# A change to a kernel

A Trainium2 kernel in raw Bass. Each change is traced through the code before it is run; then its result is given, and at the end why.

## The kernel

This version passes the check below.

~~~python
from contextlib import ExitStack
import concourse.bass as bass
from concourse import mybir
F32 = mybir.dt.float32
F32R = mybir.dt.float32r
F16 = mybir.dt.float16
I32 = mybir.dt.int32
ALU = mybir.AluOpType
ACT = mybir.ActivationFunctionType
P = 128
CHUNK = 256
TILES = CHUNK // P
QUAD = 32
ROWS_QUAD = P // 4
PAIRED = 2
OH_BUFS = 4
HOT_AHEAD = 2
ONE_HOT_MAX = 1000
def uniform_groups(features, most):
    groups = []
    for f in features:
        g = groups[-1] if groups else None
        if g and len(g) < most and (len(g) == 1 or f - g[-1] == g[-1] - g[-2]):
            g.append(f)
        else:
            groups.append([f])
    return groups
def stepped(group):
    step = group[1] - group[0] if len(group) > 1 else 1
    return slice(group[0], group[-1] + 1, step)
def build(nc, dense, ids, ids_t, tables, W1, b1, W2, b2, W3, scratch, out):
    B, D = dense.shape
    F = len(tables) + 1
    HID1, HID2 = W2.shape
    NPAIR = F * (F - 1) // 2
    CHUNKS = B // CHUNK
    KP = -(-NPAIR // P)
    KD = KP
    M1, M2 = HID1 // P, HID2 // P
    assert D == P and W1.shape[0] == D + NPAIR + D and F <= QUAD
    hot = [t for t, tab in enumerate(tables) if tab.shape[0] <= ONE_HOT_MAX]
    VOCAB = tables[hot[0]].shape[0]
    CK = -(-VOCAB // P)
    VP = VOCAB // CK
    assert all(tables[t].shape[0] == VP * CK for t in hot) and VOCAB <= 2048
    gathered = [t for t in range(len(tables)) if t not in hot]
    NGATH = len(gathered)
    slot_of = {t + 1: n for n, t in enumerate(gathered)}
    groups = uniform_groups([0] + [t + 1 for t in gathered], 4)
    NGRP = len(groups)
    units = [hot[n:n + PAIRED] for n in range(0, len(hot), PAIRED)]
    UNITS = len(units)
    STEPS = UNITS * CK
    GB = 4
    GBANKS = ROWS_QUAD // GB
    FM = F - 1
    ACT_QUADS, DVE_QUADS = (0, 1), (2, 3)
    reads = []
    base = 0
    for f in range(F - 1):
        g = f + 1
        while g < F:
            row = base + g - f - 1
            n = min(F - g, P - row % P)
            reads.append((f, g, n, row // P, row % P))
            g += n
        base += F - 1 - f
    NREAD = len(reads)
    places = [("turn", q) for q in range(NGRP)] + [("gram", kb) for kb in range(GBANKS)]
    mlp_products = ([(1, m, k) for m in range(M1) for k in range(KP + 1)]
                    + [(2, m, k) for m in range(M2) for k in range(M1)]
                    + [(3, 0, k) for k in range(M2)])
    MLP_GROUPS = M1 + M2 + 1
    SPLIT_AT = 3
    def mlp_at(tl, place):
        n, of = places.index(place) - SPLIT_AT - 1, len(places) - SPLIT_AT - 1
        total = len(mlp_products)
        return mlp_products[n * total // of:(n + 1) * total // of] if tl == TILES - 1 and n >= 0 else []
    def hot_at(tl, place, ahead=0):
        n, of = tl * len(places) + places.index(place), TILES * len(places)
        first = n * STEPS // of + ahead if n else 0
        return range(first, min((n + 1) * STEPS // of + ahead, STEPS))
    def slice_rows(k):
        return P if k == KD else min(P, NPAIR - k * P)
    def last_of_group(layer, k):
        return k == {1: KP, 2: M1 - 1, 3: M2 - 1}[layer]
    def group_index(layer, m):
        return m if layer == 1 else M1 + m if layer == 2 else M1 + M2
    with ExitStack() as ctx:
        def sb(name, shape, dt):
            return ctx.enter_context(nc.sbuf_tensor(name, shape, dt))
        def psum(name, shape):
            return ctx.enter_context(nc.psum_tensor(name, shape, F32))
        def sem(name):
            return ctx.enter_context(nc.semaphore(name))
        idx = sb("idx", [P, 4, len(tables)], I32)
        dense_in = sb("dense_in", [P, 4, D], F32)
        rows = sb("rows", [P, 2, NGATH, D], F32)
        turned = sb("turned", [P, 2, CHUNK, QUAD], F32)
        tab_hi = sb("tab_hi", [P, len(hot), CK, D], F32R)
        tab_lo = sb("tab_lo", [P, len(hot), CK, D], F32R)
        onehot = sb("onehot", [P, OH_BUFS, PAIRED, CHUNK], F32R)
        ids_f = sb("ids_f", [P, B], F16)
        pick = sb("pick", [P, len(hot), P], F16)
        row_no_i = sb("row_no_i", [P, CK], I32)
        row_no = sb("row_no", [P, CK], F32)
        ident = sb("ident", [P, P], F32)
        gram = sb("gram", [P, 2, FM, CHUNK // 4], F32)
        pairs = sb("pairs", [P, KP, CHUNK], F32)
        x_hi = sb("x_hi", [P, KP + 1, CHUNK], F32R)
        x_lo = sb("x_lo", [P, KP + 1, CHUNK], F32R)
        w1_hi = sb("w1_hi", [P, KP + 1, HID1], F32R)
        w1_lo = sb("w1_lo", [P, KP + 1, HID1], F32R)
        w2 = sb("w2", [P, M1, HID2], F32)
        w3 = sb("w3", [P, M2], F32)
        bias1 = sb("bias1", [P, M1], F32)
        bias2 = sb("bias2", [P, M2], F32)
        h1 = sb("h1", [P, M1, CHUNK], F32)
        h2 = sb("h2", [P, M2, CHUNK], F32)
        y = h1[0:1, 0, :]
        STAGES = 3
        stage = [gram[:].rearrange("p c g i -> p (c g i)")[0:VP, n * CK * D:(n + 1) * CK * D] for n in range(STAGES)]
        spare = turned[:, 1, :, :].rearrange("p b f -> p (b f)")
        W1_SIZE = (KP + 1) * HID1
        w1_in = spare[:, 0:W1_SIZE].rearrange("p (k n) -> p k n", k=KP + 1)
        w1_again = spare[:, W1_SIZE:W1_SIZE + HID1]
        ids_in = spare[0:len(tables), W1_SIZE + HID1:W1_SIZE + HID1 + B].bitcast(I32)
        ps_turn = [psum(f"ps_turn{n}", [P, 4, P]) for n in range(2)]
        ps_gram = [psum(f"ps_gram{n}", [P, 512]) for n in range(2)]
        ps_ids = psum("ps_ids", [P, PAIRED, CHUNK])
        ps_hot = psum("ps_hot", [P, PAIRED, CHUNK])
        ps_mlp = [psum(f"ps_mlp{n}", [P, 512]) for n in range(2)]
        idx_in = [sem(f"idx_in{n}") for n in range(4)]
        dense_up = [sem(f"dense_up{n}") for n in range(4)]
        gathers = [sem(f"gathers{n}") for n in range(4)]
        tiles_begun = sem("tiles_begun")
        ids_up = sem("ids_up")
        ids_ready = sem("ids_ready")
        stage_up = [sem(f"stage_up{n}") for n in range(STAGES)]
        hi_ready = sem("hi_ready")
        lo_ready = sem("lo_ready")
        w_up = sem("w_up")
        w1_added = sem("w1_added")
        w1_hi_ready = sem("w1_hi_ready")
        w1_ready = sem("w1_ready")
        x_hi_ready = sem("x_hi_ready")
        x_ready = sem("x_ready")
        const_ready = sem("const_ready")
        row_no_ready = sem("row_no_ready")
        pads_ready = sem("pads_ready")
        turn_ready = sem("turn_ready")
        turn_out = sem("turn_out")
        ids_spread = sem("ids_spread")
        hot_ready = sem("hot_ready")
        hot_used = sem("hot_used")
        look_out = sem("look_out")
        gram_ready = sem("gram_ready")
        gram_out_a = sem("gram_out_a")
        gram_out_v = sem("gram_out_v")
        gram_stored = sem("gram_stored")
        pairs_up = sem("pairs_up")
        mlp_ready = sem("mlp_ready")
        mlp_out = sem("mlp_out")
        y_stored = sem("y_stored")
        TURN0 = 2 * NGRP
        CONSTS = 4 + len(hot)
        MLP0 = MLP_GROUPS
        block_ = ctx.enter_context(nc.Block())
        def gram_src(kb, j):
            return ps_gram[kb % 2][j * QUAD:(j + 1) * QUAD, 0:GB * 4 * FM].rearrange(
                "f (i s g) -> f s i g", s=4, g=FM)[:, j, :, :]
        def gram_dst(par, tl, kb, j):
            at = tl * ROWS_QUAD + kb * GB
            return gram[j * QUAD:(j + 1) * QUAD, par, :, at:at + GB].rearrange("f g i -> f i g")
        full, rest = NPAIR // P, NPAIR % P
        def input_parts(to, par):
            parts = [(to[:, 0:full, :], pairs[:, 0:full, :])] if full else []
            if rest:
                parts.append((to[0:rest, full, :], pairs[0:rest, full, :]))
            parts.append((to[:, KD, :].rearrange("d (j l i) -> d j l i", j=4, l=TILES),
                          turned[:, par, :, 0].rearrange("d (l i j) -> d j l i", l=TILES, j=4)))
            return parts
        def weight_parts(*tensors):
            return [tuple(t[0:n, a:b, :] for t in tensors)
                    for n, a, b in ((P, 0, full), (rest, full, full + 1), (P, KD, KD + 1)) if n and b > a]
        LOOPS = (CHUNKS - 2) // 2
        EARLY_TURN = (UNITS // 2) * CK + CK // 2
        def both(p):
            return [(2 * p + 1, 1, p), (2 * p + 2, 0, p + 1)]
        @block_.sync
        def _(sp):
            def load_tile(row, tt):
                sp.dma_start(idx[:, tt, :], ids[bass.ds(row, P), :]).then_inc(idx_in[tt], 16)
                sp.dma_start(dense_in[:, tt, :], dense[bass.ds(row, P), :]).then_inc(dense_up[tt], 16)
            def chunk_step(c, par, nth, prefetch):
                if prefetch:
                    for tl in range(TILES):
                        sp.wait_ge(turn_ready, TURN0 + NGRP * (TILES * c + tl + 1))
                        load_tile((c + 2) * CHUNK + tl * P, TILES * par + tl)
                sp.wait_ge(gram_out_a, TILES * GBANKS * (c + 1) + 2)
                sp.wait_ge(gram_out_v, TILES * GBANKS * (c + 1) + 2)
                sp.dma_start(scratch[c], gram[:, par, :, :]).then_inc(gram_stored, 16)
                if not (isinstance(c, int) and c == 0):
                    sp.wait_ge(x_ready, c)
                sp.wait_ge(gram_stored, 16 * (c + 1))
                for f, g, n, k, r in reads:
                    src = scratch[c].rearrange("(j f) g i -> f g j i", f=QUAD)[f, g - 1:g - 1 + n]
                    dst = pairs[r:r + n, k, :].rearrange("r (j i) -> r j i", j=4)
                    sp.dma_start(dst, src).then_inc(pairs_up, 16)
            load_tile(0, 0)
            sp.dma_start(ids_in, ids_t).then_inc(ids_up, 16)
            for n, t in enumerate(hot):
                if n >= STAGES:
                    sp.wait_ge(lo_ready, n - STAGES + 1)
                sp.dma_start(stage[n % STAGES], tables[t].rearrange("(p c) d -> p (c d)", c=CK)).then_inc(
                    stage_up[n % STAGES], 16)
                if n < 3:
                    load_tile((n + 1) * P, n + 1)
            chunk_step(0, 0, 0, True)
            with sp.Fori(0, LOOPS - 1) as p:
                for c, par, nth in both(p):
                    chunk_step(c, par, nth, True)
            for c, par, nth in both(LOOPS - 1):
                chunk_step(c, par, nth, c + 2 < CHUNKS)
            chunk_step(CHUNKS - 1, 1, CHUNKS // 2 - 1, False)
            sp.wait_ge(y_stored, 16 * CHUNKS)
        @block_.gpsimd
        def _(pool):
            nc.gpsimd.memset(pick[:], 0.0).then_inc(const_ready, 1)
            nc.gpsimd.memset(ident[:], 0.0).then_inc(const_ready, 1)
            nc.gpsimd.iota(row_no_i[:], [[1, CK]], base=0, channel_multiplier=CK).then_inc(const_ready, 1)
            pool.wait_ge(const_ready, 3)
            for n, t in enumerate(hot):
                nc.gpsimd.affine_select(out=pick[:, n, :], in_=pick[:, n, :], compare_op=ALU.not_equal, fill=1.0,
                                        base=-t, pattern=[[0, P]], channel_multiplier=1).then_inc(const_ready, 1)
            nc.gpsimd.affine_select(out=ident[:], in_=ident[:], compare_op=ALU.not_equal, fill=1.0, base=0,
                                    pattern=[[-1, P]], channel_multiplier=1).then_inc(const_ready, 1)
            with pool.Fori(0, CHUNKS // 2) as p:
                for tt in range(4):
                    pool.wait_ge(idx_in[tt], 16 * (p + 1))
                    pool.wait_ge(turn_ready, NGRP * (4 * p + tt + 1))
                    pool.sem_inc(tiles_begun, 1)
                    for n, t in enumerate(gathered):
                        pool.indirect_dma_start(
                            rows[:, tt % 2, n, :], None, tables[t],
                            bass.IndirectOffsetOnAxis(ap=idx[:, tt, t:t + 1], axis=0)).then_inc(gathers[tt], 16)
        @block_.tensor
        def _(pe):
            def spread_ids(chunk, u):
                if u or not (isinstance(chunk, int) and chunk == 0):
                    pe.wait_ge(hot_ready, chunk * STEPS + u * CK)
                for n in range(len(units[u])):
                    last = nc.tensor.matmul(ps_ids[:, n, :], pick[:, u * PAIRED + n, :],
                                            ids_f[:, bass.ds(chunk * CHUNK, CHUNK)], start=True, stop=True)
                last.then_inc(ids_spread, 1)
            def hot_step(chunk, s, tables_new=False):
                u, step = divmod(s, CK)
                if s == 0:
                    spread_ids(chunk, 0)
                if step == 0:
                    if tables_new:
                        pe.wait_ge(lo_ready, u * PAIRED + len(units[u]))
                    pe.wait_ge(look_out, chunk * UNITS + u + 1)
                pe.wait_ge(hot_ready, chunk * STEPS + s + 1)
                for n in range(len(units[u])):
                    for part, tab in enumerate((tab_hi, tab_lo)):
                        last = nc.tensor.matmul(ps_hot[:, n, :], tab[0:VP, u * PAIRED + n, step, :],
                                                onehot[0:VP, s % OH_BUFS, n, :],
                                                start=(step == 0 and part == 0 and n == 0),
                                                stop=(step == CK - 1 and part == 1), skip_group_check=True)
                last.then_inc(hot_used, 1)
                if step == CK - 2 and u + 1 < UNITS:
                    spread_ids(chunk, u + 1)
            def mlp_product(c, layer, m, k):
                g = group_index(layer, m)
                ps = ps_mlp[g % 2][:, 0:CHUNK]
                if k == 0:
                    pe.wait_ge(mlp_out, MLP_GROUPS * c + max(g, 1))
                if layer == 1:
                    if m == 0 and k == 0:
                        pe.wait_ge(x_ready, c + 1)
                    r = slice_rows(k)
                    for n, (w, x) in enumerate(((w1_hi, x_hi), (w1_hi, x_lo), (w1_lo, x_hi))):
                        last = nc.tensor.matmul(ps, w[0:r, k, m * P:(m + 1) * P], x[0:r, k, :],
                                                start=k == 0 and n == 0, stop=k == KP and n == 2)
                elif layer == 2:
                    pe.wait_ge(mlp_out, MLP_GROUPS * c + k + 2)
                    last = nc.tensor.matmul(ps, w2[:, k, m * P:(m + 1) * P], h1[:, k, :],
                                            start=k == 0, stop=k == M1 - 1)
                else:
                    pe.wait_ge(mlp_out, MLP_GROUPS * c + M1 + k + 2)
                    last = nc.tensor.matmul(ps[0:1, :], w3[:, k:k + 1], h2[:, k, :],
                                            start=k == 0, stop=k == M2 - 1)
                if last_of_group(layer, k):
                    last.then_inc(mlp_ready, 1)
            def turn_tile(c, par, nth, tl, mlp, hot_next):
                tt = TILES * par + tl
                pe.wait_ge(dense_up[tt], 16 * (nth + 1))
                pe.wait_ge(gathers[tt], 16 * NGATH * (nth + 1))
                for q, group in enumerate(groups):
                    pe.wait_ge(turn_out, NGRP * (TILES * c + tl) + q + 1)
                    for n, f in enumerate(group):
                        src = rows[:, tl, slot_of[f], :] if f else dense_in[:, tt, :]
                        last = nc.tensor.transpose(ps_turn[(NGRP * tt + q) % 2][:, n, :], src, ident[:])
                    last.then_inc(turn_ready, 1)
                    beside(c, tl, ("turn", q), mlp, hot_next)
            def multiply_tile(c, par, tl, mlp, hot_next):
                pe.wait_ge(turn_out, NGRP * (TILES * c + tl + 1) + 2)
                pe.wait_ge(look_out, UNITS * (c + 1) + 1)
                for kb in range(GBANKS):
                    gram_bank(par, tl, kb, GBANKS * (TILES * c + tl) + kb)
                    beside(c, tl, ("gram", kb), mlp, hot_next)
            def beside(c, tl, place, mlp, hot_next):
                if hot_next:
                    for s in hot_at(tl, place):
                        hot_step(c + 1, s)
                if mlp:
                    for product in mlp_at(tl, place):
                        mlp_product(c - 1, *product)
            def chunk_step(c, par, nth, mlp=True, hot_next=True):
                for tl in range(TILES):
                    turn_tile(c, par, nth, tl, mlp, hot_next)
                    multiply_tile(c, par, tl, mlp, hot_next)
            def gram_bank(par, tl, kb, before):
                pe.wait_ge(gram_out_a, before + 1)
                pe.wait_ge(gram_out_v, before + 1)
                for i in range(GB):
                    at = tl * P + 4 * (kb * GB + i)
                    four = turned[:, par, at:at + 4, :]
                    last = nc.tensor.matmul(ps_gram[kb % 2][:, i * 4 * FM:(i + 1) * 4 * FM],
                                            four.rearrange("d b f -> d (b f)"), four[:, :, 1:F],
                                            start=True, stop=True)
                last.then_inc(gram_ready, 1)
            pe.sem_inc(turn_ready, TURN0)
            pe.sem_inc(mlp_ready, MLP0)
            pe.sem_inc(hot_used, OH_BUFS)
            pe.wait_ge(const_ready, CONSTS)
            pe.wait_ge(ids_ready, 1)
            for s in range(STEPS):
                hot_step(0, s, tables_new=True)
                if s == EARLY_TURN:
                    turn_tile(0, 0, 0, 0, False, False)
            pe.wait_ge(pads_ready, 2)
            for q in range(NGRP):
                beside(0, 0, ("turn", q), False, True)
            multiply_tile(0, 0, 0, False, True)
            turn_tile(0, 0, 0, 1, False, True)
            pe.wait_ge(pads_ready, 3)
            multiply_tile(0, 0, 1, False, True)
            pe.wait_ge(w1_ready, 1)
            with pe.Fori(0, LOOPS) as p:
                for c, par, nth in both(p):
                    chunk_step(c, par, nth)
            chunk_step(CHUNKS - 1, 1, CHUNKS // 2 - 1, hot_next=False)
            for product in mlp_products:
                mlp_product(CHUNKS - 1, *product)
        @block_.scalar
        def _(act):
            def take_turned(c, par, tl, q):
                group = groups[q]
                ps = ps_turn[(NGRP * (TILES * par + tl) + q) % 2]
                act.wait_ge(turn_ready, TURN0 + NGRP * (TILES * c + tl) + q + 1)
                dst = turned[:, par, tl * P:(tl + 1) * P, stepped(group)].rearrange("d b f -> d f b")
                nc.scalar.activation(dst, ps[:, 0:len(group), :], ACT.Copy).then_inc(turn_out, 1)
            def take_lookups(c, par, u):
                act.wait_ge(hot_used, OH_BUFS + c * STEPS + (u + 1) * CK)
                for n, t in enumerate(units[u]):
                    last = nc.scalar.activation(turned[:, par, :, t + 1], ps_hot[:, n, :], ACT.Copy)
                last.then_inc(look_out, 1)
            def take_gram(c, par, nth, tl, kb):
                act.wait_ge(gram_ready, GBANKS * (TILES * c + tl) + kb + 1)
                if tl == 0 and kb == 0 and not (isinstance(nth, int) and nth == 0):
                    act.wait_ge(gram_stored, 16 * (c - 1))
                for j in ACT_QUADS:
                    last = nc.scalar.activation(gram_dst(par, tl, kb, j), gram_src(kb, j), ACT.Copy)
                last.then_inc(gram_out_a, 1)
            def take_mlp(c, layer, m, k):
                if not last_of_group(layer, k):
                    return
                g = group_index(layer, m)
                ps = ps_mlp[g % 2][:, 0:CHUNK]
                act.wait_ge(mlp_ready, MLP0 + MLP_GROUPS * c + g + 1)
                if layer == 1:
                    if m == 0 and not (isinstance(c, int) and c == 0):
                        act.wait_ge(y_stored, 16 * c)
                    nc.scalar.activation(h1[:, m, :], ps[:], ACT.Relu, bias=bias1[:, m:m + 1]).then_inc(mlp_out, 1)
                elif layer == 2:
                    nc.scalar.activation(h2[:, m, :], ps[:], ACT.Relu, bias=bias2[:, m:m + 1]).then_inc(mlp_out, 1)
                else:
                    nc.scalar.activation(y.rearrange("o (l i j) -> o j l i", j=4, l=TILES),
                                         ps[0:1, :].rearrange("o (j l i) -> o j l i", j=4, l=TILES),
                                         ACT.Copy).then_inc(mlp_out, 1)
                    act.wait_ge(mlp_out, MLP_GROUPS * (c + 1) + 1)
                    act.dma_start(out[bass.ds(c * CHUNK, CHUNK), :].rearrange("b o -> o b"), y).then_inc(y_stored, 16)
            def split_input(c, par):
                act.wait_ge(pairs_up, 16 * NREAD * (c + 1))
                for to, of in input_parts(x_hi, par):
                    last = nc.scalar.activation(to, of, ACT.Copy)
                last.then_inc(x_hi_ready, 1)
            def turn_tile(c, par, tl, mlp, hot_next):
                for q in range(NGRP):
                    take_turned(c, par, tl, q)
                    if mlp and tl == TILES - 1 and q == SPLIT_AT:
                        split_input(c - 1, 1 - par)
                    beside(c, par, tl, ("turn", q), mlp, hot_next)
            def multiply_tile(c, par, nth, tl, mlp, hot_next):
                for kb in range(GBANKS):
                    take_gram(c, par, nth, tl, kb)
                    beside(c, par, tl, ("gram", kb), mlp, hot_next)
            def beside(c, par, tl, place, mlp, hot_next):
                if hot_next:
                    for s in hot_at(tl, place):
                        if s % CK == CK - 1:
                            take_lookups(c + 1, 1 - par, s // CK)
                if mlp:
                    for product in mlp_at(tl, place):
                        take_mlp(c - 1, *product)
            def chunk_step(c, par, nth, mlp=True, hot_next=True):
                for tl in range(TILES):
                    turn_tile(c, par, tl, mlp, hot_next)
                    multiply_tile(c, par, nth, tl, mlp, hot_next)
            act.sem_inc(turn_out, 2)
            act.sem_inc(look_out, 1)
            act.sem_inc(mlp_out, 1)
            act.sem_inc(gram_out_a, 2)
            act.dma_start(w1_in[:, KD, :], W1[0:D, :]).then_inc(w_up, 16)
            act.dma_start(w1_again, W1[D + NPAIR:, :]).then_inc(w_up, 16)
            for k in range(KP):
                act.dma_start(w1_in[0:slice_rows(k), k, :], W1[D + k * P:D + k * P + slice_rows(k), :]).then_inc(w_up, 16)
            act.dma_start(w2[:], W2.rearrange("(k p) n -> p k n", p=P)).then_inc(w_up, 16)
            with nc.allow_non_contiguous_dma(reason="a few columns of biases and of the last layer"):
                act.dma_start(w3[:], W3.rearrange("(k p) o -> p (k o)", p=P)).then_inc(w_up, 16)
                act.dma_start(bias1[:], b1.rearrange("(m p) -> p m", p=P)).then_inc(w_up, 16)
                act.dma_start(bias2[:], b2.rearrange("(m p) -> p m", p=P)).then_inc(w_up, 16)
            for s in range(STEPS):
                for n, t in enumerate(hot):
                    if s == max(n // PAIRED - 1, 0) * CK:
                        act.wait_ge(stage_up[n % STAGES], 16 * (n // STAGES + 1))
                        nc.scalar.activation(tab_hi[0:VP, n, :, :],
                                             stage[n % STAGES].rearrange("p (c d) -> p c d", c=CK),
                                             ACT.Copy).then_inc(hi_ready, 1)
                if s % CK == CK - 1:
                    take_lookups(0, 0, s // CK)
                if s == EARLY_TURN:
                    turn_tile(0, 0, 0, False, False)
            act.wait_ge(w1_added, 1)
            for to, of in weight_parts(w1_hi, w1_in):
                last = nc.scalar.activation(to, of, ACT.Copy)
            last.then_inc(w1_hi_ready, 1)
            act.wait_ge(w1_ready, 1)
            for q in range(NGRP):
                beside(0, 0, 0, ("turn", q), False, True)
            multiply_tile(0, 0, 0, 0, False, True)
            turn_tile(0, 0, 1, False, True)
            multiply_tile(0, 0, 0, 1, False, True)
            with act.Fori(0, LOOPS) as p:
                for c, par, nth in both(p):
                    chunk_step(c, par, nth)
            chunk_step(CHUNKS - 1, 1, CHUNKS // 2 - 1, hot_next=False)
            split_input(CHUNKS - 1, 1)
            for product in mlp_products:
                take_mlp(CHUNKS - 1, *product)
        @block_.vector
        def _(dve):
            def make_hot(chunk, s):
                u, step = divmod(s, CK)
                if step == 0:
                    dve.wait_ge(ids_spread, chunk * UNITS + u + 1)
                dve.wait_ge(hot_used, chunk * STEPS + s + 1)
                w = len(units[u])
                nc.vector.tensor_scalar(onehot[0:VP, s % OH_BUFS, 0:w, :], ps_ids[0:VP, 0:w, :],
                                        row_no[0:VP, step:step + 1], None, ALU.is_equal).then_inc(hot_ready, 1)
            def take_gram(c, par, nth, tl, kb):
                dve.wait_ge(gram_ready, GBANKS * (TILES * c + tl) + kb + 1)
                if tl == 0 and kb == 0 and not (isinstance(nth, int) and nth == 0):
                    dve.wait_ge(gram_stored, 16 * (c - 1))
                for j in DVE_QUADS:
                    last = nc.vector.tensor_copy(gram_dst(par, tl, kb, j), gram_src(kb, j))
                last.then_inc(gram_out_v, 1)
            def split_input(c, par):
                dve.wait_ge(x_hi_ready, c + 1)
                for (to, of), (hi, _) in zip(input_parts(x_lo, par), input_parts(x_hi[:].bitcast(F32), par)):
                    last = nc.vector.tensor_tensor(to, of, hi, ALU.subtract)
                last.then_inc(x_ready, 1)
            def chunk_step(c, par, nth, mlp=True, hot_next=True):
                for tl in range(TILES):
                    for place in places:
                        if mlp and tl == TILES - 1 and place == ("turn", SPLIT_AT):
                            split_input(c - 1, 1 - par)
                        if hot_next:
                            for s in hot_at(tl, place, HOT_AHEAD):
                                make_hot(c + 1, s)
                        if place[0] == "gram":
                            take_gram(c, par, nth, tl, place[1])
            dve.sem_inc(gram_out_v, 2)
            nc.vector.memset(ids_f[:].bitcast(F32), 0.0).then_inc(pads_ready, 1)
            dve.wait_ge(pads_ready, 1)
            dve.wait_ge(ids_up, 16)
            nc.vector.tensor_scalar(ids_f[0:len(tables), :], ids_in, 2047.0, None, ALU.min).then_inc(ids_ready, 1)
            nc.vector.memset(turned[:, 0, :, F:QUAD], 0.0).then_inc(pads_ready, 1)
            dve.wait_ge(const_ready, CONSTS)
            nc.vector.tensor_copy(row_no[:], row_no_i[:]).then_inc(row_no_ready, 1)
            dve.wait_ge(row_no_ready, 1)
            def low_part(n):
                dve.wait_ge(hi_ready, n + 1)
                nc.vector.tensor_tensor(tab_lo[0:VP, n, :, :], stage[n % STAGES].rearrange("p (c d) -> p c d", c=CK),
                                        tab_hi[0:VP, n, :, :].bitcast(F32), ALU.subtract).then_inc(lo_ready, 1)
            for s in range(STEPS):
                if s % CK == 0:
                    for n in range(len(units[s // CK])):
                        low_part(s // CK * PAIRED + n)
                make_hot(0, s)
            dve.wait_ge(w_up, 16 * (KP + 6))
            nc.vector.tensor_tensor(w1_in[:, KD, :], w1_in[:, KD, :], w1_again, ALU.add).then_inc(w1_added, 1)
            dve.wait_ge(w1_added, 1)
            dve.wait_ge(w1_hi_ready, 1)
            for to, of, hi in weight_parts(w1_lo, w1_in, w1_hi[:].bitcast(F32)):
                last = nc.vector.tensor_tensor(to, of, hi, ALU.subtract)
            last.then_inc(w1_ready, 1)
            dve.wait_ge(w1_ready, 1)
            nc.vector.memset(turned[:, 1, :, F:QUAD], 0.0).then_inc(pads_ready, 1)
            chunk_step(0, 0, 0, mlp=False)
            with dve.Fori(0, LOOPS) as p:
                for c, par, nth in both(p):
                    chunk_step(c, par, nth)
            chunk_step(CHUNKS - 1, 1, CHUNKS // 2 - 1, hot_next=False)
            split_input(CHUNKS - 1, 1)
_TABLES = [f"tbl_{n}" for n in range(26)]
_INS = ["r_dense_output", "ids", "W_top1", "b_top1", "W_top2", "b_top2", "W_top3"] + _TABLES
def kernel(**inputs):
    import numpy as _np
    import concourse.bacc as _bacc
    from concourse import mybir as _mybir
    from concourse.bass_utils import run_bass_kernel_spmd as _run
    nc = _bacc.Bacc("TRN2", target_bir_lowering=False, num_devices=1)
    arrays, aps = {}, {}
    given = {name: inputs[name] for name in _INS}
    given["ids_t"] = _np.asarray(inputs["ids"]).T
    for name, value in given.items():
        a = _np.ascontiguousarray(value)
        arrays[f"in_{name}"] = a
        aps[name] = nc.dram_tensor(f"in_{name}", a.shape, _mybir.dt.from_np(a.dtype), kind="ExternalInput").ap()
    rows, dt = aps["ids"].shape[0], _mybir.dt.float32
    out = nc.dram_tensor("out", (rows, 1), dt, kind="ExternalOutput").ap()
    features = len(_TABLES) + 1
    scratch = nc.dram_tensor("gram_scratch", (rows // CHUNK, P, features - 1, CHUNK // 4), dt, kind="Internal").ap()
    build(nc, aps["r_dense_output"], aps["ids"], aps["ids_t"], [aps[t] for t in _TABLES], aps["W_top1"],
          aps["b_top1"], aps["W_top2"], aps["b_top2"], aps["W_top3"], scratch, out)
    r = _run(nc, [arrays], core_ids=[0])
    return r.results[0]["out"]
~~~

## The check

Each version is built for the chip and then run in the instruction-level simulator with its race detector on. The run must end, and the outputs must be finite and agree with the reference within bounds. A version can fail by a data race, a semaphore race, a deadlock, NaN or inf, wrong values, a read of memory that it has not written, or a refusal by the build. The simulator fills memory that was never written with NaN and refuses most reads of bytes that still belong to an earlier tile. The race detector takes semaphore waits and drains, with what follows from them, as order. Queue order serves between TensorE's matmuls and transposes, except in the row-tile case below; on another engine it does not order a compute instruction's write after an earlier compute instruction's read, whatever the distance. It also counts as data races, when nothing orders them, two engines on one PSUM bank and 32-partition quadrant, reads included; two matmuls from different row tiles of one tiling mode into one bank and quadrant; and two Pool instructions in which different Q7 cores both read or both write the same 16 partitions, the cores being counted from each operand's start partition. A wait on an engine's compute instruction covers its earlier compute instructions. Most reads of SBUF or PSUM bytes last written under another tensor's name are refused, padding included.

## Change 1, to the kernel above

~~~diff
--- before.py
+++ after.py
@@ -15,7 +15,7 @@
 PAIRED = 2
 OH_BUFS = 4
 HOT_AHEAD = 2
-ONE_HOT_MAX = 1000
+HOT_TABLES = 7
 def uniform_groups(features, most):
     groups = []
     for f in features:
@@ -38,7 +38,7 @@
     KD = KP
     M1, M2 = HID1 // P, HID2 // P
     assert D == P and W1.shape[0] == D + NPAIR + D and F <= QUAD
-    hot = [t for t, tab in enumerate(tables) if tab.shape[0] <= ONE_HOT_MAX]
+    hot = sorted(sorted(range(len(tables)), key=lambda t: tables[t].shape[0])[:HOT_TABLES])
     VOCAB = tables[hot[0]].shape[0]
     CK = -(-VOCAB // P)
     VP = VOCAB // CK
@@ -120,11 +120,11 @@
         y = h1[0:1, 0, :]
         STAGES = 3
         stage = [gram[:].rearrange("p c g i -> p (c g i)")[0:VP, n * CK * D:(n + 1) * CK * D] for n in range(STAGES)]
-        spare = turned[:, 1, :, :].rearrange("p b f -> p (b f)")
-        W1_SIZE = (KP + 1) * HID1
-        w1_in = spare[:, 0:W1_SIZE].rearrange("p (k n) -> p k n", k=KP + 1)
-        w1_again = spare[:, W1_SIZE:W1_SIZE + HID1]
-        ids_in = spare[0:len(tables), W1_SIZE + HID1:W1_SIZE + HID1 + B].bitcast(I32)
+        ids_in = turned[0:len(tables), 1, :, :].rearrange("p b f -> p (b f)")[:, 0:B].bitcast(I32)
+        flat = [t[:].rearrange("p m n -> p (m n)") for t in (h1, h2, pairs)]
+        w1_dense, w1_again = flat[0][:, 0:HID1], flat[0][:, HID1:2 * HID1]
+        w1_in = [flat[1][:, 0:HID1], flat[2][:, 0:HID1], flat[0][:, HID1:2 * HID1]]
+        assert KP == len(w1_in)
         ps_turn = [psum(f"ps_turn{n}", [P, 4, P]) for n in range(2)]
         ps_gram = [psum(f"ps_gram{n}", [P, 512]) for n in range(2)]
         ps_ids = psum("ps_ids", [P, PAIRED, CHUNK])
@@ -140,6 +140,8 @@
         hi_ready = sem("hi_ready")
         lo_ready = sem("lo_ready")
         w_up = sem("w_up")
+        w1_dense_up = sem("w1_dense_up")
+        w1_up = [sem(f"w1_up{k}") for k in range(KP)]
         w1_added = sem("w1_added")
         w1_hi_ready = sem("w1_hi_ready")
         w1_ready = sem("w1_ready")
@@ -180,19 +182,23 @@
             parts.append((to[:, KD, :].rearrange("d (j l i) -> d j l i", j=4, l=TILES),
                           turned[:, par, :, 0].rearrange("d (l i j) -> d j l i", l=TILES, j=4)))
             return parts
-        def weight_parts(*tensors):
-            return [tuple(t[0:n, a:b, :] for t in tensors)
-                    for n, a, b in ((P, 0, full), (rest, full, full + 1), (P, KD, KD + 1)) if n and b > a]
+        w1_slices = [(KD, w1_dense)] + list(enumerate(w1_in))
         LOOPS = (CHUNKS - 2) // 2
         EARLY_TURN = (UNITS // 2) * CK + CK // 2
         def both(p):
             return [(2 * p + 1, 1, p), (2 * p + 2, 0, p + 1)]
+        last_reads = ([r for n, r in enumerate(reads) if n % 3 != 2], reads[2::3])
+        def read_pairs(eng, c, read):
+            f, g, n, k, row = read
+            src = scratch[c].rearrange("(j f) g i -> f g j i", f=QUAD)[f, g - 1:g - 1 + n]
+            dst = pairs[row:row + n, k, :].rearrange("r (j i) -> r j i", j=4)
+            eng.dma_start(dst, src).then_inc(pairs_up, 16)
         @block_.sync
         def _(sp):
             def load_tile(row, tt):
                 sp.dma_start(idx[:, tt, :], ids[bass.ds(row, P), :]).then_inc(idx_in[tt], 16)
                 sp.dma_start(dense_in[:, tt, :], dense[bass.ds(row, P), :]).then_inc(dense_up[tt], 16)
-            def chunk_step(c, par, nth, prefetch):
+            def chunk_step(c, par, nth, prefetch, shared=None):
                 if prefetch:
                     for tl in range(TILES):
                         sp.wait_ge(turn_ready, TURN0 + NGRP * (TILES * c + tl + 1))
@@ -203,12 +209,10 @@
                 if not (isinstance(c, int) and c == 0):
                     sp.wait_ge(x_ready, c)
                 sp.wait_ge(gram_stored, 16 * (c + 1))
-                for f, g, n, k, r in reads:
-                    src = scratch[c].rearrange("(j f) g i -> f g j i", f=QUAD)[f, g - 1:g - 1 + n]
-                    dst = pairs[r:r + n, k, :].rearrange("r (j i) -> r j i", j=4)
-                    sp.dma_start(dst, src).then_inc(pairs_up, 16)
+                for read in reads if shared is None else shared[0]:
+                    read_pairs(sp, c, read)
+            sp.dma_start(ids_in, ids_t).then_inc(ids_up, 16)
             load_tile(0, 0)
-            sp.dma_start(ids_in, ids_t).then_inc(ids_up, 16)
             for n, t in enumerate(hot):
                 if n >= STAGES:
                     sp.wait_ge(lo_ready, n - STAGES + 1)
@@ -222,7 +226,7 @@
                     chunk_step(c, par, nth, True)
             for c, par, nth in both(LOOPS - 1):
                 chunk_step(c, par, nth, c + 2 < CHUNKS)
-            chunk_step(CHUNKS - 1, 1, CHUNKS // 2 - 1, False)
+            chunk_step(CHUNKS - 1, 1, CHUNKS // 2 - 1, False, last_reads)
             sp.wait_ge(y_stored, 16 * CHUNKS)
         @block_.gpsimd
         def _(pool):
@@ -244,6 +248,10 @@
                         pool.indirect_dma_start(
                             rows[:, tt % 2, n, :], None, tables[t],
                             bass.IndirectOffsetOnAxis(ap=idx[:, tt, t:t + 1], axis=0)).then_inc(gathers[tt], 16)
+            pool.wait_ge(gram_stored, 16 * CHUNKS)
+            pool.wait_ge(x_ready, CHUNKS - 1)
+            for read in last_reads[1]:
+                read_pairs(pool, CHUNKS - 1, read)
         @block_.tensor
         def _(pe):
             def spread_ids(chunk, u):
@@ -304,6 +312,9 @@
                         last = nc.tensor.transpose(ps_turn[(NGRP * tt + q) % 2][:, n, :], src, ident[:])
                     last.then_inc(turn_ready, 1)
                     beside(c, tl, ("turn", q), mlp, hot_next)
+            def mlp_whole(c):
+                for product in mlp_products:
+                    mlp_product(c, *product)
             def multiply_tile(c, par, tl, mlp, hot_next):
                 pe.wait_ge(turn_out, NGRP * (TILES * c + tl + 1) + 2)
                 pe.wait_ge(look_out, UNITS * (c + 1) + 1)
@@ -340,20 +351,24 @@
                 hot_step(0, s, tables_new=True)
                 if s == EARLY_TURN:
                     turn_tile(0, 0, 0, 0, False, False)
-            pe.wait_ge(pads_ready, 2)
+            pe.wait_ge(pads_ready, 3)
             for q in range(NGRP):
                 beside(0, 0, ("turn", q), False, True)
             multiply_tile(0, 0, 0, False, True)
             turn_tile(0, 0, 0, 1, False, True)
-            pe.wait_ge(pads_ready, 3)
             multiply_tile(0, 0, 1, False, True)
-            pe.wait_ge(w1_ready, 1)
+            pe.wait_ge(w1_ready, KP + 1)
+            pe.wait_ge(w_up, 16 * 4)
             with pe.Fori(0, LOOPS) as p:
                 for c, par, nth in both(p):
                     chunk_step(c, par, nth)
-            chunk_step(CHUNKS - 1, 1, CHUNKS // 2 - 1, hot_next=False)
-            for product in mlp_products:
-                mlp_product(CHUNKS - 1, *product)
+            c, par, nth = CHUNKS - 1, 1, CHUNKS // 2 - 1
+            turn_tile(c, par, nth, 0, False, False)
+            multiply_tile(c, par, 0, False, False)
+            mlp_whole(c - 1)
+            turn_tile(c, par, nth, 1, False, False)
+            multiply_tile(c, par, 1, False, False)
+            mlp_whole(c)
         @block_.scalar
         def _(act):
             def take_turned(c, par, tl, q):
@@ -397,6 +412,10 @@
                 for to, of in input_parts(x_hi, par):
                     last = nc.scalar.activation(to, of, ACT.Copy)
                 last.then_inc(x_hi_ready, 1)
+            def mlp_whole(c, par):
+                split_input(c, par)
+                for product in mlp_products:
+                    take_mlp(c, *product)
             def turn_tile(c, par, tl, mlp, hot_next):
                 for q in range(NGRP):
                     take_turned(c, par, tl, q)
@@ -423,10 +442,13 @@
             act.sem_inc(look_out, 1)
             act.sem_inc(mlp_out, 1)
             act.sem_inc(gram_out_a, 2)
-            act.dma_start(w1_in[:, KD, :], W1[0:D, :]).then_inc(w_up, 16)
-            act.dma_start(w1_again, W1[D + NPAIR:, :]).then_inc(w_up, 16)
+            act.dma_start(w1_dense, W1[0:D, :]).then_inc(w1_dense_up, 16)
+            act.dma_start(w1_again, W1[D + NPAIR:, :]).then_inc(w1_dense_up, 16)
             for k in range(KP):
-                act.dma_start(w1_in[0:slice_rows(k), k, :], W1[D + k * P:D + k * P + slice_rows(k), :]).then_inc(w_up, 16)
+                if k == KP - 1:
+                    act.wait_ge(w1_added, 1)
+                act.dma_start(w1_in[k][0:slice_rows(k), :],
+                              W1[D + k * P:D + k * P + slice_rows(k), :]).then_inc(w1_up[k], 16)
             act.dma_start(w2[:], W2.rearrange("(k p) n -> p k n", p=P)).then_inc(w_up, 16)
             with nc.allow_non_contiguous_dma(reason="a few columns of biases and of the last layer"):
                 act.dma_start(w3[:], W3.rearrange("(k p) o -> p (k o)", p=P)).then_inc(w_up, 16)
@@ -443,23 +465,26 @@
                     take_lookups(0, 0, s // CK)
                 if s == EARLY_TURN:
                     turn_tile(0, 0, 0, False, False)
-            act.wait_ge(w1_added, 1)
-            for to, of in weight_parts(w1_hi, w1_in):
-                last = nc.scalar.activation(to, of, ACT.Copy)
-            last.then_inc(w1_hi_ready, 1)
-            act.wait_ge(w1_ready, 1)
             for q in range(NGRP):
                 beside(0, 0, 0, ("turn", q), False, True)
             multiply_tile(0, 0, 0, 0, False, True)
+            for k, of in w1_slices:
+                if k != KD:
+                    act.wait_ge(w1_up[k], 16)
+                rows_k = slice_rows(k)
+                nc.scalar.activation(w1_hi[0:rows_k, k, :], of[0:rows_k, :], ACT.Copy).then_inc(w1_hi_ready, 1)
             turn_tile(0, 0, 1, False, True)
             multiply_tile(0, 0, 0, 1, False, True)
             with act.Fori(0, LOOPS) as p:
                 for c, par, nth in both(p):
                     chunk_step(c, par, nth)
-            chunk_step(CHUNKS - 1, 1, CHUNKS // 2 - 1, hot_next=False)
-            split_input(CHUNKS - 1, 1)
-            for product in mlp_products:
-                take_mlp(CHUNKS - 1, *product)
+            c, par, nth = CHUNKS - 1, 1, CHUNKS // 2 - 1
+            turn_tile(c, par, 0, False, False)
+            multiply_tile(c, par, nth, 0, False, False)
+            mlp_whole(c - 1, 1 - par)
+            turn_tile(c, par, 1, False, False)
+            multiply_tile(c, par, nth, 1, False, False)
+            mlp_whole(c, par)
         @block_.vector
         def _(dve):
             def make_hot(chunk, s):
@@ -482,22 +507,23 @@
                 for (to, of), (hi, _) in zip(input_parts(x_lo, par), input_parts(x_hi[:].bitcast(F32), par)):
                     last = nc.vector.tensor_tensor(to, of, hi, ALU.subtract)
                 last.then_inc(x_ready, 1)
-            def chunk_step(c, par, nth, mlp=True, hot_next=True):
-                for tl in range(TILES):
-                    for place in places:
-                        if mlp and tl == TILES - 1 and place == ("turn", SPLIT_AT):
-                            split_input(c - 1, 1 - par)
-                        if hot_next:
-                            for s in hot_at(tl, place, HOT_AHEAD):
-                                make_hot(c + 1, s)
-                        if place[0] == "gram":
-                            take_gram(c, par, nth, tl, place[1])
+            def multiply_tile(c, par, nth, tl, mlp=False, hot_next=True):
+                for place in places:
+                    if mlp and tl == TILES - 1 and place == ("turn", SPLIT_AT):
+                        split_input(c - 1, 1 - par)
+                    if hot_next:
+                        for s in hot_at(tl, place, HOT_AHEAD):
+                            make_hot(c + 1, s)
+                    if place[0] == "gram":
+                        take_gram(c, par, nth, tl, place[1])
             dve.sem_inc(gram_out_v, 2)
             nc.vector.memset(ids_f[:].bitcast(F32), 0.0).then_inc(pads_ready, 1)
             dve.wait_ge(pads_ready, 1)
             dve.wait_ge(ids_up, 16)
             nc.vector.tensor_scalar(ids_f[0:len(tables), :], ids_in, 2047.0, None, ALU.min).then_inc(ids_ready, 1)
-            nc.vector.memset(turned[:, 0, :, F:QUAD], 0.0).then_inc(pads_ready, 1)
+            dve.wait_ge(ids_ready, 1)
+            for par in range(2):
+                nc.vector.memset(turned[:, par, :, F:QUAD], 0.0).then_inc(pads_ready, 1)
             dve.wait_ge(const_ready, CONSTS)
             nc.vector.tensor_copy(row_no[:], row_no_i[:]).then_inc(row_no_ready, 1)
             dve.wait_ge(row_no_ready, 1)
@@ -510,21 +536,24 @@
                     for n in range(len(units[s // CK])):
                         low_part(s // CK * PAIRED + n)
                 make_hot(0, s)
-            dve.wait_ge(w_up, 16 * (KP + 6))
-            nc.vector.tensor_tensor(w1_in[:, KD, :], w1_in[:, KD, :], w1_again, ALU.add).then_inc(w1_added, 1)
-            dve.wait_ge(w1_added, 1)
-            dve.wait_ge(w1_hi_ready, 1)
-            for to, of, hi in weight_parts(w1_lo, w1_in, w1_hi[:].bitcast(F32)):
-                last = nc.vector.tensor_tensor(to, of, hi, ALU.subtract)
-            last.then_inc(w1_ready, 1)
-            dve.wait_ge(w1_ready, 1)
-            nc.vector.memset(turned[:, 1, :, F:QUAD], 0.0).then_inc(pads_ready, 1)
-            chunk_step(0, 0, 0, mlp=False)
+            multiply_tile(0, 0, 0, 0)
+            dve.wait_ge(w1_dense_up, 32)
+            nc.vector.tensor_tensor(w1_dense, w1_dense, w1_again, ALU.add).then_inc(w1_added, 1)
+            for n, (k, of) in enumerate(w1_slices):
+                dve.wait_ge(w1_hi_ready, n + 1)
+                rows_k = slice_rows(k)
+                nc.vector.tensor_tensor(w1_lo[0:rows_k, k, :], of[0:rows_k, :], w1_hi[0:rows_k, k, :].bitcast(F32),
+                                        ALU.subtract).then_inc(w1_ready, 1)
+            multiply_tile(0, 0, 0, 1)
             with dve.Fori(0, LOOPS) as p:
                 for c, par, nth in both(p):
-                    chunk_step(c, par, nth)
-            chunk_step(CHUNKS - 1, 1, CHUNKS // 2 - 1, hot_next=False)
-            split_input(CHUNKS - 1, 1)
+                    for tl in range(TILES):
+                        multiply_tile(c, par, nth, tl, mlp=True)
+            c, par, nth = CHUNKS - 1, 1, CHUNKS // 2 - 1
+            multiply_tile(c, par, nth, 0, hot_next=False)
+            split_input(c - 1, 1 - par)
+            multiply_tile(c, par, nth, 1, hot_next=False)
+            split_input(c, par)
 _TABLES = [f"tbl_{n}" for n in range(26)]
 _INS = ["r_dense_output", "ids", "W_top1", "b_top1", "W_top2", "b_top2", "W_top3"] + _TABLES
 def kernel(**inputs):
~~~

### Trace

1. The diff, in order.
 - `ONE_HOT_MAX` gives way to `HOT_TABLES = 7`; `hot` becomes the seven smallest tables. It feeds UNITS, STEPS, NGATH, groups.
 - `spare` goes. `ids_in` moves to the start of `turned[..., 1]`. `w1_dense`, `w1_again` and `w1_in[2]` lie in `h1`, `w1_in[0]` in `h2`, `w1_in[1]` in `pairs`. An assert sets KP to 3.
 - New semaphores: `w1_dense_up`, `w1_up[k]`.
 - `weight_parts` gives way to `w1_slices`; `read_pairs` is shared, and the last chunk's reads are split between SP and Pool.
 - SP issues `ids_in` first. Pool gets a tail with two waits.
 - PE: `pads_ready` 3 early, `w1_ready` KP + 1, `w_up` 64; the last chunk is restructured with `mlp_whole`.
 - ACT: W1 loads on new semaphores, with a wait on `w1_added` inside the load loop; the W1 high parts move after the first multiply.
 - DVE: both pad memsets early; `multiply_tile` per tile; the W1 add and low parts move after the first multiply; the tail is restructured.

2. Sizes. There are 26 tables, so F = 27, NPAIR = 27·26/2 = 351, KP = 3, KD = 3, full = 2, rest = 95. The assert `KP == len(w1_in)` holds with 3. `h1` has M1·256 = 2·HID1 columns, so [0:HID1] and [HID1:2·HID1] exactly fill it. `pairs` has 768 columns and `h2` 2·HID2. Whether HID1 fits in those depends on W1 and W2 shapes that are not printed. Closed on the visible part.

3. Hot tables. `uniform_groups` and `units` take any list; with seven, UNITS = 4 and the last unit has one table. `spread_ids`, `hot_step`, `make_hot` and `take_lookups` all use `units[u]`. The vocabulary equality assert depends on table sizes not printed. If VOCAB is at most 1000, CK is at most 8, and three stages take 3·8·128 = 3072 of gram's 2·26·64 = 3328 columns. This closes.

4. Does the early memset of `turned[:, 1, :, F:QUAD]` overwrite ids before they are read? `ids_in` occupies that buffer. The `tensor_scalar` that reads it increments `ids_ready`, and `dve.wait_ge(ids_ready, 1)` stands before both memsets. `pads_ready` goes 1, 2, 3, so PE's wait for 3 covers both. Closed by that wait.

5. Are the new W1 buffers written before being read? `w1_dense` and `w1_again`: two DMAs of 16 on `w1_dense_up`, and DVE waits 32. `w1_up[k]` gets 16 and ACT waits 16 for each k. ACT's high part of KD has no wait of its own on the sum; the wait on `w1_added` in the load loop precedes it in ACT's program. `w1_in[2]` overwrites `w1_again`, whose reader is the add that increments `w1_added`. That wait is therefore needed, and its place matters.

6. Where does ACT stand at that wait? ACT's program begins with four `sem_inc`, the two dense DMAs, then
 `for k in range(KP):` `if k == KP - 1:` `act.wait_ge(w1_added, 1)`.
 Trip k = 0 issues into `h2`; k = 1 issues into `pairs`; at k = 2 ACT waits for `w1_added` ≥ 1. Behind it on ACT are the k = 2 load, the `w2`, `w3`, `bias1` and `bias2` DMAs, and then the whole `for s in range(STEPS)` loop, where at s = 0 `nc.scalar.activation(tab_hi...)` increments `hi_ready`. So while ACT waits, `hi_ready` = 0. ACT runs one in-order stream, and a wait holds what follows it; the Trainium skill calls the ScalarE queue strict FIFO.

7. Who increments `w1_added`? Only DVE: `nc.vector.tensor_tensor(w1_dense, w1_dense, w1_again, ALU.add).then_inc(w1_added, 1)`. DVE's program up to there is: the ids memset, `ids_up` ≥ 16, the clip, the pads, the `const_ready` wait, the `row_no` copy, then `for s in range(STEPS)`. At s = 0, `low_part(0)` runs `dve.wait_ge(hi_ready, 1)`. After all STEPS come `multiply_tile(0, 0, 0, 0)`, the `w1_dense_up` wait, and only then the add.

8. Can any other line raise `hi_ready` or `w1_added`? `hi_ready` appears in one `then_inc`, in ACT's step loop. `w1_added` appears in one `then_inc`, in DVE. No `sem_inc` seeds either. The seeded semaphores are `turn_ready`, `mlp_ready`, `hot_used`, `turn_out`, `look_out`, `mlp_out`, `gram_out_a` and `gram_out_v`. So DVE waits at `hi_ready` 0 for ACT, and ACT waits at `w1_added` 0 for DVE. The cycle has two edges and needs no timing assumption. Before the change, ACT's wait on `w1_added` stood after the STEPS loop, where the tables were already split.

9. The rest of the machine then. PE does `spread_ids(0, 0)` and waits `lo_ready` ≥ 2, which DVE cannot raise. SP issues the first three stage loads and waits `lo_ready` ≥ 1 at n = 3. Pool may gather tiles 0 and 1 thanks to TURN0, then waits for `turn_ready`. Every engine stops.

10. Could a race come before the stop? The accesses that run are: DMAs into `h1`, `h2`, `pairs`, `idx`, `dense_in`, `stage` and `rows`; the consts; the ids spread. `ps_ids` is written by PE after `ids_ready`, and DVE's read of it is never reached. `pick` and `ident` are behind `const_ready` 3 for `affine_select`. `stage` in `gram` is written and not yet read. `h1`, `h2` and `pairs` have no other user so early. None conflicts.

11. Remaining places, briefly. Pool's tail waits `gram_stored` 16·CHUNKS and `x_ready` CHUNKS − 1, the same two conditions as SP's. `pairs_up` is awaited at its full total 16·NREAD·(c + 1), so the split over two queues leaves no ambiguity of count. PE's `w_up` ≥ 64 matches the four remaining loads `w2`, `w3`, `bias1`, `bias2`. None of these is reached.

12. Weighing. The unprinted shapes (HID1 against 768, and equal vocabularies) leave a small chance of a build refusal. The circular wait of steps 6 to 8 follows on every schedule and sits in the opening section, before any output. The forecast is a hang, with ACT at `w1_added` and DVE at `hi_ready`.

Verdict before the run: it deadlocks (chance of passing: 2 in 100).

### Result

The version deadlocked.

~~~text
DeadlockException: Deadlock detected!
simulate(): machine quiescent with 7 timeline(s) still parked — deadlock:
  Core 0: DVE waits for ACT, ACT waits for DVE.
  The program has branches, so an instruction said to be still to come may never run.
  Core 0: DVE is stuck at I-3595 (TensorTensor, kernel.py:532): hi_ready (Sem118) is 0 and must be >= 1. ACT I-2893 (Activation, kernel.py:461) would add 1, but comes 6 instructions after I-2887, where ACT is stuck; 6 more instructions would add to it.
  Core 0: ACT is stuck at I-2887 (DMACopy, kernel.py:450): w1_added (Sem125) is 0 and must be >= 1. DVE I-3740 (TensorTensor, kernel.py:541) would add 1, but comes 80 instructions after I-3595, where DVE is stuck.
  Core 0: PL is stuck at I-777 (EventSemaphore, just before kernel.py:248): turn_ready (Sem133) is 14 and must be >= 21. PE I-1044 (Matmult, kernel.py:312) would add 1, but comes 95 instructions after I-923, where PE is stuck; 55 more instructions would add to it.
  Core 0: PE is stuck at I-923 (EventSemaphore, just before kernel.py:275): lo_ready (Sem119) is 0 and must be >= 2. DVE I-3595 (TensorTensor, kernel.py:532) would add 1, but DVE is stuck at it; 6 more instructions would add to it.
  Core 0: SP is stuck at I-65 (DMACopy, kernel.py:219): lo_ready (Sem119) is 0 and must be >= 1. DVE I-3595 (TensorTensor, kernel.py:532) would add 1, but DVE is stuck at it; 6 more instructions would add to it.
~~~

## Trying a fix

Steps 6 to 8 found it: ACT is stuck at I-2887 on `w1_added`, DVE at I-3595 on `hi_ready`. The wait and the `k == KP - 1` load must follow ACT's first `multiply_tile`, still ahead of the first W1 high part, which needs the sum.

~~~diff
--- before.py
+++ after.py
@@ -445,7 +445,5 @@
             act.dma_start(w1_dense, W1[0:D, :]).then_inc(w1_dense_up, 16)
             act.dma_start(w1_again, W1[D + NPAIR:, :]).then_inc(w1_dense_up, 16)
-            for k in range(KP):
-                if k == KP - 1:
-                    act.wait_ge(w1_added, 1)
+            for k in range(KP - 1):
                 act.dma_start(w1_in[k][0:slice_rows(k), :],
                               W1[D + k * P:D + k * P + slice_rows(k), :]).then_inc(w1_up[k], 16)
@@ -469,4 +467,8 @@
                 beside(0, 0, 0, ("turn", q), False, True)
             multiply_tile(0, 0, 0, 0, False, True)
+            act.wait_ge(w1_added, 1)
+            k = KP - 1
+            act.dma_start(w1_in[k][0:slice_rows(k), :],
+                          W1[D + k * P:D + k * P + slice_rows(k), :]).then_inc(w1_up[k], 16)
             for k, of in w1_slices:
                 if k != KD:
~~~

ACT now splits the tables and finishes tile 0 before it waits, so DVE can reach the add without anything still to come from ACT. The moved load still follows the add's read of `w1_again`, and `w1_up[2]` still gets 16. PE's `w1_ready` wait orders later writes of `h1` and `h2`; the full gram counts protect `pairs`. The risk is a fault in the later code, such as the split last reads, that the hang hid. Chance of passing: 87 in 100.

The patched version stopped with an error in the simulator.

~~~text
RuntimeError: Attempt to update semaphore #143 pairs_up in software dma but it must start at 0 and instead its value is 3168
~~~

### A second try, on top of the first

The first fault is gone: ACT and DVE pass the W1 opening, and a fault behind the hang shows. Pool's tail calls `read_pairs`, whose software DMA adds to `pairs_up`, which SP's DMAs already raised. The 26 row runs cross rows 128 and 256, so NREAD = 28; 3168/16 = 198 fits 7·28 + 2, likely seven whole chunks and two reads of an eighth. A software DMA's semaphore must start at 0, as the Trainium skill's DMA page also says of first use. The line at fault is `read_pairs(pool, CHUNKS - 1, read)` with the shared counter. Pool's reads need a semaphore of their own, and ACT's last `split_input` must await both totals. That keeps the split over two queues; `gathers` is already Pool's alone.

~~~diff
--- before.py
+++ after.py
@@ -162,4 +162,5 @@
         gram_stored = sem("gram_stored")
         pairs_up = sem("pairs_up")
+        pool_pairs_up = sem("pool_pairs_up")
         mlp_ready = sem("mlp_ready")
         mlp_out = sem("mlp_out")
@@ -189,9 +190,9 @@
             return [(2 * p + 1, 1, p), (2 * p + 2, 0, p + 1)]
         last_reads = ([r for n, r in enumerate(reads) if n % 3 != 2], reads[2::3])
-        def read_pairs(eng, c, read):
+        def read_pairs(eng, c, read, up=pairs_up):
             f, g, n, k, row = read
             src = scratch[c].rearrange("(j f) g i -> f g j i", f=QUAD)[f, g - 1:g - 1 + n]
             dst = pairs[row:row + n, k, :].rearrange("r (j i) -> r j i", j=4)
-            eng.dma_start(dst, src).then_inc(pairs_up, 16)
+            eng.dma_start(dst, src).then_inc(up, 16)
         @block_.sync
         def _(sp):
@@ -252,5 +253,5 @@
             pool.wait_ge(x_ready, CHUNKS - 1)
             for read in last_reads[1]:
-                read_pairs(pool, CHUNKS - 1, read)
+                read_pairs(pool, CHUNKS - 1, read, pool_pairs_up)
         @block_.tensor
         def _(pe):
@@ -409,5 +410,9 @@
                     act.dma_start(out[bass.ds(c * CHUNK, CHUNK), :].rearrange("b o -> o b"), y).then_inc(y_stored, 16)
             def split_input(c, par):
-                act.wait_ge(pairs_up, 16 * NREAD * (c + 1))
+                if isinstance(c, int) and c == CHUNKS - 1:
+                    act.wait_ge(pairs_up, 16 * (NREAD * c + len(last_reads[0])))
+                    act.wait_ge(pool_pairs_up, 16 * len(last_reads[1]))
+                else:
+                    act.wait_ge(pairs_up, 16 * NREAD * (c + 1))
                 for to, of in input_parts(x_hi, par):
                     last = nc.scalar.activation(to, of, ACT.Copy)
~~~

`pool_pairs_up` is 0 at Pool's first direct read and only Pool raises it, to 9·16 = 144. SP gives the last chunk 19 reads, so `pairs_up` ends at 16·(28·(CHUNKS − 1) + 19), the count ACT now awaits. DVE follows through `x_hi_ready`. Pool's waits still protect `pairs` and `scratch`. The remaining risk is one more semaphore, or a race in the restructured last chunk that the run had not reached. Chance of passing: 88 in 100.

The patched version passed the check.

The run confirms that the program ends with outputs within bounds; the patched version was not run on a chip. Both faults are cured. The last run tested the moved load and the new semaphore together. The change's two-queue split stays; the last W1 load gives up its place in ACT's opening, beside the table splits. Other places, not run: DVE's add, with its `w1_dense_up` wait, before its STEPS loop, or Pool's nine reads, with their two waits, on ACT's queue.

## Why change 1 failed

The deciding rule is that an unmet wait holds everything behind it in that engine's program; in this code neither semaphore has another source. Before the change ACT's `act.wait_ge(w1_added, 1)` guarded no load, because `w1_again` had its own part of `spare`. The Trainium skill page on the architecture gives each engine its own instruction stream, synchronised only through semaphores, so a chip would hang too (not run).

The second fault's rule is about the counter's state, not its total: a semaphore must stand at 0 when a DMA issued by Pool first uses it. Before the change SP issued every read into `pairs`, so the shared counter never met a software DMA.

The trace in hindsight. The forecast of a deadlock was right, and for the real cause. Steps 6 to 8 decided it: the place of ACT's wait, the place of DVE's add, and the single source of each semaphore. Step 9's parked waits agree with the message. Step 10's list leaves out the load of `ids_in`, the writes of `ids_f` and the pad memsets, which their semaphores order; its conclusion holds. Steps 2 and 3 rested on shapes that are not printed; the program was built, so the doubt about a build refusal is settled.

Step 11 fell short on `pairs_up`. Its total is right, but the step weighed only the total and not the value at which Pool's first read meets the semaphore. The run after the first try stopped there, and the patched version gives Pool its own counter.

To carry over. When a buffer's reuse adds a wait to an engine's program, list what that engine still has to signal behind the wait, and check whether the awaited increment's engine needs any of it first, directly or through other engines. When DMAs move to Pool, check also that their semaphore is 0 at Pool's first use of it.
